# Moving the row-maximum work of the first two attention heads into the expert-value loop (tensor and vector engine schedules, PSUM slots, waits)

A Trainium2 kernel in raw Bass, reviewed for correctness before it was run.

## The reference

~~~python
import numpy as np
import jax
import jax.numpy as jnp
def _softmax(x, axis=-1):
    return jax.nn.softmax(x, axis=axis)
def _gelu(x):
    return jax.nn.gelu(x, approximate=True)
def _silu(x):
    return jax.nn.silu(x)
def _sigmoid(x):
    return jax.nn.sigmoid(x)
def _layernorm(x, axis=-1, eps=1e-05):
    m = jnp.mean(x, axis=axis, keepdims=True)
    v = jnp.var(x, axis=axis, keepdims=True)
    return (x - m) / jnp.sqrt(v + eps)
def _scatter_add(tgt, idx, src, axis=0):
    return tgt.at[idx].add(src)
def _segment_sum(src, seg, n):
    return jax.ops.segment_sum(src, seg, n)
kernel_name = 'mk_adaln_d1_jaxref_r8_c0910b'
def setup_inputs(seed: int=0):
    np.random.seed(seed)
    _w = jnp.asarray
    def _L0_attn_setup():
        import jax, jax.numpy as jnp
        import numpy as np
        NUM_HEADS = 16
        BASE = 10000.0
        def _rope(t, cos_t, sin_t):
            k_max = t.shape[-1] // 2
            tr = t.reshape(*t.shape[:-1], k_max, 2)
            x0, x1 = (tr[..., 0], tr[..., 1])
            out = jnp.stack([cos_t * x0 - sin_t * x1, sin_t * x0 + cos_t * x1], axis=-1)
            return out.reshape(t.shape)
        key = jax.random.key(seed)
        ks = jax.random.split(key, 5)
        b, n, c = (4, 512, 128)
        return {'x': jax.random.normal(ks[0], (b, n, c), jnp.float32), 'W_qk': jax.random.normal(ks[1], (2 * c, c), jnp.float32) * 0.02, 'b_qk': jax.random.normal(ks[2], (2 * c,), jnp.float32) * 0.02, 'lepe_w': jax.random.normal(ks[3], (c, 1, 3), jnp.float32) * 0.1, 'lepe_b': jax.random.normal(ks[4], (c,), jnp.float32) * 0.02}
    _L0_attn_in = _L0_attn_setup()
    def _L0_ffn_setup():
        import jax, jax.numpy as jnp
        import numpy as np
        B, N, DIM = (2, 256, 128)
        HEADS, DIM_HEAD, EXPERTS = (8, 64, 8)
        SCALE = DIM_HEAD ** (-0.5)
        key = jax.random.key(seed)
        ks = jax.random.split(key, 6)
        dim_inner = HEADS * DIM_HEAD
        return {'x': jax.random.normal(ks[0], (B, N, DIM), jnp.float32), 'w_q': jax.random.normal(ks[1], (DIM, dim_inner), jnp.float32) * 0.02, 'w_k': jax.random.normal(ks[2], (DIM, dim_inner), jnp.float32) * 0.02, 'w_gate': jax.random.normal(ks[3], (DIM, HEADS * EXPERTS), jnp.float32) * 0.02, 'value_experts': jax.random.normal(ks[4], (EXPERTS, HEADS, DIM, DIM_HEAD), jnp.float32) * 0.02, 'output_experts': jax.random.normal(ks[5], (EXPERTS, HEADS, DIM_HEAD, DIM), jnp.float32) * 0.02}
    _L0_ffn_in = _L0_ffn_setup()
    _L0_c = _w((lambda *s: np.random.randn(*s).astype(np.float32) * 0.05)(4, 128))
    _L0_wmod = _w((lambda *s: np.random.randn(*s).astype(np.float32) * 0.05)(128, 6 * 128) * 128 ** (-0.5))
    _d = {'L0_attn_x': _L0_attn_in['x'], 'L0_attn_W_qk': _L0_attn_in['W_qk'], 'L0_attn_b_qk': _L0_attn_in['b_qk'], 'L0_attn_lepe_w': _L0_attn_in['lepe_w'], 'L0_attn_lepe_b': _L0_attn_in['lepe_b'], 'L0_ffn_w_q': _L0_ffn_in['w_q'], 'L0_ffn_w_k': _L0_ffn_in['w_k'], 'L0_ffn_w_gate': _L0_ffn_in['w_gate'], 'L0_ffn_value_experts': _L0_ffn_in['value_experts'], 'L0_ffn_output_experts': _L0_ffn_in['output_experts'], 'L0_c': _L0_c, 'L0_wmod': _L0_wmod}
    _x0 = _d['L0_attn_x']
    _d['L0_attn_x'] = jax.random.normal(jax.random.fold_in(jax.random.key(seed), 1), (4, 1024, 128), dtype=_x0.dtype)
    del _x0
    return _d
def reference(L0_attn_x, L0_attn_W_qk, L0_attn_b_qk, L0_attn_lepe_w, L0_attn_lepe_b, L0_ffn_w_q, L0_ffn_w_k, L0_ffn_w_gate, L0_ffn_value_experts, L0_ffn_output_experts, L0_c, L0_wmod):
    def _L0_attn_ref(x, W_qk, b_qk, lepe_w, lepe_b):
        import jax, jax.numpy as jnp
        import numpy as np
        NUM_HEADS = 16
        BASE = 10000.0
        def _rope(t, cos_t, sin_t):
            k_max = t.shape[-1] // 2
            tr = t.reshape(*t.shape[:-1], k_max, 2)
            x0, x1 = (tr[..., 0], tr[..., 1])
            out = jnp.stack([cos_t * x0 - sin_t * x1, sin_t * x0 + cos_t * x1], axis=-1)
            return out.reshape(t.shape)
        b, n, c = x.shape
        h = NUM_HEADS
        d = c // h
        k_max = c // 2
        theta = 1.0 / BASE ** (jnp.arange(k_max, dtype=jnp.float32) / k_max)
        cos_t, sin_t = (jnp.cos(theta), jnp.sin(theta))
        qk = x @ W_qk.T + b_qk
        q = jax.nn.elu(qk[..., :c]) + 1.0
        k = jax.nn.elu(qk[..., c:]) + 1.0
        q_rope = _rope(q, cos_t, sin_t).reshape(b, n, h, d).transpose(0, 2, 1, 3)
        k_rope = _rope(k, cos_t, sin_t).reshape(b, n, h, d).transpose(0, 2, 1, 3)
        qh = q.reshape(b, n, h, d).transpose(0, 2, 1, 3)
        kh = k.reshape(b, n, h, d).transpose(0, 2, 1, 3)
        vh = x.reshape(b, n, h, d).transpose(0, 2, 1, 3)
        z = 1.0 / (jnp.einsum('bhnd,bhd->bhn', qh, kh.mean(axis=2)) + 1e-06)
        kv = jnp.einsum('bhnd,bhne->bhde', k_rope, vh) * (1.0 / n)
        attn = jnp.einsum('bhnd,bhde->bhne', q_rope, kv) * z[..., None]
        out = attn.transpose(0, 2, 1, 3).reshape(b, n, c)
        v_cn = x.transpose(0, 2, 1)
        pe = jax.lax.conv_general_dilated(v_cn, lepe_w, window_strides=(1,), padding=((1, 1),), feature_group_count=c, dimension_numbers=('NCH', 'OIH', 'NCH'))
        pe = pe + lepe_b[None, :, None]
        return out + pe.transpose(0, 2, 1)
    def _L0_ffn_ref(x, w_q, w_k, w_gate, value_experts, output_experts):
        import jax, jax.numpy as jnp
        import numpy as np
        B, N, DIM = (2, 256, 128)
        HEADS, DIM_HEAD, EXPERTS = (8, 64, 8)
        SCALE = DIM_HEAD ** (-0.5)
        b, n, _ = x.shape
        q = (x @ w_q).reshape(b, n, HEADS, DIM_HEAD).transpose(0, 2, 1, 3)
        k = (x @ w_k).reshape(b, n, HEADS, DIM_HEAD).transpose(0, 2, 1, 3)
        gates = jax.nn.sigmoid((x @ w_gate).reshape(b, n, HEADS, EXPERTS).transpose(0, 2, 1, 3))
        sel = jnp.argmax(gates, axis=-1)
        gm = jax.nn.one_hot(sel, EXPERTS, dtype=x.dtype) * gates
        values = jnp.einsum('bhne,ehdk,bnd->bhnk', gm, value_experts, x)
        sim = jnp.einsum('bhid,bhjd->bhij', q * SCALE, k)
        causal_mask = jnp.triu(jnp.ones((n, n), dtype=bool), 1)
        sim = jnp.where(causal_mask, jnp.finfo(sim.dtype).min, sim)
        attn = jax.nn.softmax(sim, axis=-1)
        out = jnp.einsum('bhij,bhjk->bhik', attn, values)
        out = jnp.einsum('bhne,ehkd,bhnk->bhnd', gm, output_experts, out)
        return out.sum(axis=1)
    x = L0_attn_x
    mod = (_silu(L0_c) @ L0_wmod).reshape(L0_c.shape[0], 6, 1, -1)
    sa, ca, ga, sb, cb, gb = (mod[:, 0], mod[:, 1], mod[:, 2], mod[:, 3], mod[:, 4], mod[:, 5])
    ga = (2 * (ga >= 0) - 1) * jnp.maximum(jnp.abs(ga), 0.25)
    gb = (2 * (gb >= 0) - 1) * jnp.maximum(jnp.abs(gb), 0.25)
    h = _layernorm(x, axis=-1) * (1 + ca) + sa
    x = x + ga * _L0_attn_ref(h, L0_attn_W_qk, L0_attn_b_qk, L0_attn_lepe_w, L0_attn_lepe_b)
    h = _layernorm(x, axis=-1) * (1 + cb) + sb
    x = x + gb * _L0_ffn_ref(h, L0_ffn_w_q, L0_ffn_w_k, L0_ffn_w_gate, L0_ffn_value_experts, L0_ffn_output_experts)
    return x
_drawn_inputs = setup_inputs
def setup_inputs(seed=0):
    import zlib
    import numpy as np
    out = dict(_drawn_inputs(seed))
    spreads = {}
    factors = {'L0_attn_W_qk': 8.0,
     'L0_attn_b_qk': 24.395,
     'L0_attn_lepe_b': 8.0,
     'L0_ffn_w_q': 8.0,
     'L0_ffn_w_k': 8.0,
     'L0_ffn_w_gate': 8.0,
     'L0_ffn_value_experts': 8.0,
     'L0_ffn_output_experts': 8.0}
    for name, (base, spread) in spreads.items():
        noise = np.random.default_rng([zlib.crc32(name.encode()), seed]).standard_normal(out[name].shape)
        drawn = base * np.exp(spread * noise) if base else spread * noise
        out[name] = jnp.asarray(drawn.astype(out[name].dtype))
    for name, factor in factors.items():
        out[name] = (out[name] * factor).astype(out[name].dtype)
    return out
~~~

## The kernel before

This version passed the check below.

Parts that the change does not touch are left out, as marked.

~~~python
from contextlib import ExitStack
import numpy as np
import concourse.bass as bass
from concourse import mybir
B, N, C = 4, 1024, 128
T = N // 128
LH = 16
LD = C // LH
H, K, E = 8, 64, 8
HP = H // 2
EC = E * K // 128
SCALE = float(K) ** -0.5
EPS = 1e-5
MASKED = -1e30
SATURATED = 17.0
MOD_SA, MOD_CA, MOD_GA, MOD_SB, MOD_CB, MOD_GB = range(6)
CONSTS = {"ident": C, "rot": C, "rot_t": C, "same_head": C, "head_of": LH, "rank": E, "expert_of": EC,
          "causal": 128, "causal_t": 128, "row_of": H * 128}
KEPT = 7
CONST_AT = {n: sum(list(CONSTS.values())[:i]) for i, n in enumerate(CONSTS)}
MAX_ORDER = [4, 0, 5, 1, 6, 2, 7, 3]
KEY_ORDER = [0, 4, 1, 5, 2, 6, 3, 7]
HEAD_ORDER = [(what, n) for what, ns in (
    ("max", (0, 1)), ("values", (0, 1)), ("score", (0,)), ("values", (2,)), ("score", (1,)),
    ("max", (2, 3)), ("score", (2,)), ("values", (3,)), ("score", (3,)),
    ("max", (4, 5)), ("values", (4,)), ("score", (4, 5)),
    ("max", (6, 7)), ("values", (5,)), ("score", (6, 7)), ("row", (0,)), ("values", (6, 7)),
) for n in ns]
PROJECTED = [2, 3, 5, 7, 8, 8, 8, 8, 8]
VALUES_MAX = [(t, e) for t in (5, 6) for e in (1, 3, 5, 7)]
P_AT = [128 * (T * j - j * (j - 1) // 2) for j in range(T + 1)]
SMALL_LOADS = 10
DVE_STEPS = 48
def adaln_block(nc, x, w_qk_t, b_q, b_k, lepe_w, lepe_b, w_q, w_k, w_gate, v_exp, o_exp, c_t, w_mod, consts, out):
    f32, bf16, u32, f32r = mybir.dt.float32, mybir.dt.bfloat16, mybir.dt.uint32, mybir.dt.float32r
    ALU, ACT, AX = mybir.AluOpType, mybir.ActivationFunctionType, mybir.AxisListType
    ctx = ExitStack()
    with ctx:
        def sb(name, shape, dt=f32):
            return ctx.enter_context(nc.sbuf_tensor(name, shape, dt))
        per_batch = {}
        def sem(name, per=0):
            made = ctx.enter_context(nc.semaphore(name))
            per_batch[id(made)] = per
            return made
        def own(h):
            return slice(K * (h % 2), K * (h % 2) + K)
        def other(h):
            return own(h + 1)
        def tiles(ap, w=C):
            return ap.rearrange("p (t c) -> p t c", c=w)
        small_loaded = sem("small_loaded")
        proj_loaded = sem("proj_loaded")
        silu_exp_ready = sem("silu_exp_ready")
        silu_ready = sem("silu_ready")
        mod_ps_ready = sem("mod_ps_ready")
        setup_ready = sem("setup_ready")
        wait_carried = sem("wait_carried")
        x_loaded = sem("x_loaded", 16)
        mod_picked = sem("mod_picked", 1)
        var_ready = sem("var_ready", 2)
        rstd_ready = sem("rstd_ready", 2)
        xn_ready = sem("xn_ready", 2 * T)
        xnT_ps = sem("xnT_ps", 2)
        hT_ready = sem("hT_ready", 1)
        h2T_ready = sem("h2T_ready", 1)
        hn_ps = sem("hn_ps", 1)
        hn_ready = sem("hn_ready", 1)
        q_ps = sem("q_ps", 1)
        k_ps = sem("k_ps", 1)
        qmin_ready = sem("qmin_ready", 1)
        kmin_ready = sem("kmin_ready", 1)
        qexp_ready = sem("qexp_ready", 1)
        kexp_ready = sem("kexp_ready", 1)
        qT_ready = sem("qT_ready", 1)
        k_ready = sem("k_ready", 1)
        conv_mid = sem("conv_mid", 1)
        conv_ready = sem("conv_ready", 1)
        kv_ps = sem("kv_ps", 1)
        kv_ready = sem("kv_ready", 1)
        kmean_ready = sem("kmean_ready", 1)
        rkv_ps = sem("rkv_ps", 1)
        rkv_ready = sem("rkv_ready", 1)
        rrkv_ps = sem("rrkv_ps", 1)
        rrkv_ready = sem("rrkv_ready", 1)
# ... lines 86 to 103 left out
        max_ps = sem("max_ps", T * H)
        max_ready = sem("max_ready", T * H)
        maxrow_ps = sem("maxrow_ps", H)
        maxrow_ready = sem("maxrow_ready", H)
        maxrow_in = sem("maxrow_in", 16 * H)
        q_hi_ready = sem("q_hi_ready", H)
# ... lines 110 to 134 left out
        def const(name, rows=128):
            at, tensor = CONST_AT[name], cst
            if at >= kept:
                at, tensor = at - kept, cst_once
            return tensor[0:rows, at:at + CONSTS[name]]
        ident = const("ident")
        wqk_sb = sb("wqk_sb", [C, 2 * C])
        bq_sb, bk_sb = sb("bq_sb", [C, 1]), sb("bk_sb", [1, C])
        bq1_sb = sb("bq1_sb", [C, 1])
        lw_sb, lb_sb = sb("lw_sb", [C, 3]), sb("lb_sb", [C, 1])
        wq_sb, wk_sb = sb("wq_sb", [C, H * K]), sb("wk_sb", [C, H * K])
        wg_sb = sb("wg_sb", [C, H * E])
        v_w = sb("v_w", [C, E, H * K])
        o_w = sb("o_w", [128, H * EC, C])
        cT_sb, sig_sb, silu_sb = sb("cT_sb", [C, B]), sb("sig_sb", [C, B]), sb("silu_sb", [C, B])
        mod_sb = sb("mod_sb", [C, 6, B])
        ga_row = sb("ga_row", [128, B, C])
        ident_b = sb("ident_b", [128, 128], bf16)
        causal_b, causal_tb = sb("causal_b", [128, 128], bf16), sb("causal_tb", [128, 128], bf16)
        row_of_b = sb("row_of_b", [H, H * 128], bf16)
        ones_sb = sb("ones_sb", [1, 128])
        half_sb = sb("half_sb", [128, T])
        x_sb, x1_sb = sb("x_sb", [128, T, C]), sb("x1_sb", [128, T, C])
        modb, gb_sb = sb("modb", [C, 6]), sb("gb_sb", [C, 1])
        stats, mv, ve = sb("stats", [128, T, 6]), sb("mv", [128, T, 2]), sb("ve", [128, T])
        rstd = sb("rstd", [128, T])
        p_sb = sb("p_sb", [128, 2, P_AT[T]])
        spare = p_sb[:, :, :].rearrange("p a n -> p (a n)")
        xn, att, x1_next = (tiles(spare[:, i * N:(i + 1) * N]) for i in range(3))
        conv, ke, qe, qT, kn = (spare[:, i * N:(i + 1) * N] for i in range(3, 8))
        lg, eq, mask = (spare[:, 4 * N + i * N // 2:4 * N + (i + 1) * N // 2].rearrange("p (t e) -> p t e", e=E)
                        for i in range(3))
        hT = sb("hT", [C, N + 2])
        h2T = sb("h2T", [C, N])
        selT = h2T[0:H, 0:N // 2].bitcast(bf16)
        v_sb = sb("v_sb", [128, T, H, K + 1])
        v_flat = v_sb[:, :, :, :].rearrange("p t h k -> p (t h k)")
        hn = v_flat[:, 0:T * (C + 1)].rearrange("p (t c) -> p t c", c=C + 1)
        yT, out_sb = v_flat[:, 2 * N:3 * N], tiles(v_flat[:, 3 * N:4 * N])
        o_sb = sb("o_sb", [128, T, H, K])
        qk = sb("qk", [128, 2, HP, N])
        q_hl, k_hh = sb("q_hl", [128, 3, N], f32r), sb("k_hh", [128, 3, N], f32r)
        q_hm, k_l1 = sb("q_hm", [128, 2, N], f32r), sb("k_l1", [128, 2, N], f32r)
        spread_all = qk[:, :, :, :].rearrange("p a h n -> p (a h) n")
        z, oT = spread_all[:, 0:4], spread_all[:, 4:8]
        wmod_sb, sign_sb = spread_all[:, 7, 0:6 * C], spread_all[:, 6, 0:B * C]
        cst_once = spread_all[:, 0:2, :].rearrange("p h n -> p (h n)")[:, 0:sum(CONSTS.values()) - kept]
        def wmod_view(m):
            return wmod_sb[:, m * C:(m + 1) * C]
        kv_sb, rkv_sb = sb("kv_sb", [C, C]), sb("rkv_sb", [C, C])
        kvz = sb("kvz", [C, C + LH])
        ksum = sb("ksum", [C, 1])
        den = sb("den", [128, T * LH])
        top, best, sel = sb("top", [128, T * H]), sb("best", [128, T * H]), sb("sel", [128, T * H])
        gate = sb("gate", [128, T * H])
        m8, mrow = sb("m8", [128, 2, T]), sb("mrow", [T, 2, 128], f32r)
        rden = sb("rden", [128, 2, 4])
        PS = ctx.enter_context(nc.psum_tensor("PS", [128, 8 * 512], f32))
        def bank(i, n=1):
            return PS[:, i * 512:(i + n) * 512]
        def max_slot(h, t):
            return bank(4 if h == 0 else 1, 2) if t >= 4 else bank(6 if h == 0 else 0)
        block = ctx.enter_context(nc.Block())
        class Counts:
            def __init__(self, eng, first=0):
                self.eng, self.held, self.start = eng, None, {}
                self.ahead = 0
                self.target = eng.alloc_register(f"{eng.engine.name}_target")
                for per in sorted({p for p in per_batch.values() if p}):
                    self.start[per] = eng.alloc_register(f"{eng.engine.name}_start_{per}")
                    eng.reg_mov(self.start[per], first * per)
            def __call__(self, sem, count):
                per = per_batch[id(sem)]
                count += any(sem is s for s in one_ahead.values()) + self.ahead * per
                assert count > 0
                if self.held != (per, count):
                    self.eng.reg_add(self.target, self.start[per], count)
                    self.held = (per, count)
                return self.target
            def next_batch(self):
                self.held = None
                for per, register in self.start.items():
                    self.eng.reg_add(register, register, per)
        @block.sync
        def _(sp):
            x_v = x.rearrange("b (t p) c -> b p t c", p=128)
            out_v = out.rearrange("b (t p) c -> b p t c", p=128)
            sp.dma_start(x_sb[:], x_v[0, :, :, :]).then_inc(x_loaded, 16)
            small = ((cT_sb[:], c_t), (wmod_sb, w_mod), (cst[:], consts[:, 0:kept]), (cst_once, consts[:, kept:]),
                     (wqk_sb[:], w_qk_t), (bq_sb[:], b_q), (bk_sb[:], b_k), (lw_sb[:], lepe_w), (lb_sb[:], lepe_b),
                     (wg_sb[:], w_gate))
            assert len(small) == SMALL_LOADS
            for dst, src in small:
                sp.dma_start(dst, src).then_inc(small_loaded, 16)
            for dst, src in ((wq_sb[:], w_q), (wk_sb[:], w_k), (v_w[:], v_exp), (o_w[:], o_exp)):
                sp.dma_start(dst, src).then_inc(proj_loaded, 16)
            upto = Counts(sp)
            sp.wait_ge(x1_ready, upto(x1_ready, 1))
            sp.dma_start(x_sb[:], x_v[1, :, :, :]).then_inc(x_loaded, 16)
            def batch(b, load_next):
                for h in range(H):
                    sp.wait_ge(maxrow_ready, upto(maxrow_ready, h + 1))
                    sp.dma_start(q_hm[other(h).start:other(h).start + 1, h % 2, :].bitcast(f32),
                                 mrow[:, h % 2, :].bitcast(f32)).then_inc(maxrow_in, 16)
                if load_next:
                    sp.wait_ge(x1_ready, upto(x1_ready, 2))
                    sp.dma_start(x_sb[:], x_v[b + 2, :, :, :]).then_inc(x_loaded, 16)
                sp.wait_ge(out_ready, upto(out_ready, 1))
                sp.dma_start(out_v[b, :, :, :], out_sb[:]).then_inc(out_stored, 16)
                upto.next_batch()
            with sp.Fori(0, B - 2) as b:
                batch(b, True)
            batch(B - 2, False)
            batch(B - 1, False)
            sp.wait_ge(out_stored, 16 * B + 1)
        @block.gpsimd
        def _(pool):
# ... lines 252 to 256 left out
            def lower_keys(h):
                if h >= 2:
                    pool.wait_ge(k_lo_ready, upto(k_lo_ready, h))
                    pool.wait_ge(score_ps, upto(score_ps, T * (h - 1)))
                else:
                    pool.wait_ge(val_ready, upto(val_ready, T if h else 6))
                pool.wait_ge(k_hi_ready, upto(k_hi_ready, h + 1))
                nc.gpsimd.tensor_tensor(k_l1[own(h), h % 2, :], qk[own(h), 1, h // 2, :],
# ... lines 265 to 297 left out
        def _(act):
# ... lines 299 to 329 left out
            def batch(last):
                def upper_parts(h, step):
# ... lines 332 to 336 left out
                    elif step == 1:
                        nc.scalar.activation(k_hh[own(h), h % 3, :], k, ACT.Copy).then_inc(k_hi_ready, 1)
                    else:
                        nc.scalar.activation(k_hh[other(h), h % 3, :], k, ACT.Copy).then_inc(k_hh_ready, 1)
                def projected(t):
# ... lines 342 to 361 left out
                for h in range(H):
                    if h >= 2:
                        act.wait_ge(av_ps, upto(av_ps, 2 * (h - 1)))
                    for n, j in enumerate(KEY_ORDER):
                        act.wait_ge(score_ps, upto(score_ps, T * h + n + 1))
                        src = bank(3, 2)[:, 128 * j:N] if j < 4 else bank(5)[:, 128 * (j - 4):512]
                        nc.scalar.activation(p_sb[:, h % 2, P_AT[j]:P_AT[j + 1]], src, ACT.Exp,
                                             scale=SCALE).then_inc(prob_ready, 1)
                        if n in (1, 3, 5) and h + 2 < H:
                            upper_parts(h + 2, n // 2)
                        if h == H - 1 and n == 1:
                            act.wait_ge(selT_ps, upto(selT_ps, 1))
                            nc.scalar.activation(selT[:], bank(0, 2)[0:H], ACT.Copy).then_inc(selT_ready, 1)
                for what in (double, 0), (double, 1), modulated, (double, 2), (double, 3), exp_keys, exp_queries, \
                        (double, 4), (double, 5), (double, 6), (double, 7), modulated_2:
                    if isinstance(what, tuple):
                        what[0](what[1])
                    elif not last:
                        upto.ahead = 1
                        what()
                        upto.ahead = 0
                act.wait_ge(z_used, upto(z_used, H * EC))
# ... lines 384 to 394 left out
        def _(dve):
# ... lines 396 to 428 left out
            def clamp(ap, sign):
                link0(v.tensor_scalar(sign, ap, 0.0, 2.0, ALU.is_ge, ALU.mult))
                link0(v.tensor_scalar(sign, sign, -1.0, None, ALU.add))
                link0(v.tensor_tensor(ap, ap, sign, ALU.mult))
                link0(v.tensor_scalar(ap, ap, 0.25, None, ALU.max))
                link0(v.tensor_tensor(ap, ap, sign, ALU.mult))
            clamp(mod_sb[:, MOD_GB, :], sign_sb[:, 0:B])
# ... lines 436 to 476 left out
            def keys():
                dve.wait_ge(kexp_ready, upto(kexp_ready, 1))
                v.scalar_tensor_tensor(kn, bank(6, 2), 1.0, ke, ALU.add, ALU.max).then_inc(k_ready, 1)
            def queries():
                dve.wait_ge(qexp_ready, upto(qexp_ready, 1))
                v.scalar_tensor_tensor(qT, bank(6, 2), bq1_sb[:], qe, ALU.add, ALU.max).then_inc(qT_ready, 1)
            def keys_values():
                dve.wait_ge(kv_ps, upto(kv_ps, 1))
# ... lines 485 to 498 left out
                dve.wait_ge(conv_mid, upto(conv_mid, 1))
                link(v.scalar_tensor_tensor(conv[:], hT[:, 0:N], lw_sb[:, 0:1], conv[:], ALU.mult, ALU.add))
                v.scalar_tensor_tensor(conv[:], hT[:, 2:N + 2], lw_sb[:, 2:3], conv[:],
                                                          ALU.mult, ALU.add).then_inc(conv_ready, 1)
            def attended():
                dve.wait_ge(att_ps, upto(att_ps, 1))
                att_h = att[:].rearrange("p t (h d) -> p (t h) d", d=LD)
                v.tensor_tensor(att_h, tiles(bank(6, 2), LD), den[:].unsqueeze(2).broadcast_to([128, T * LH, LD]),
                                ALU.mult).then_inc(att_ready, 1)
            def residual():
                dve.wait_ge(conv_ps, upto(conv_ps, 1))
                link(v.tensor_tensor(att[:], att[:], tiles(bank(6, 2)), ALU.add))
            def residual_2(nb):
                link(v.tensor_tensor(att[:], att[:], ga_row[:, bass.ds(nb, 1), :].broadcast_to([128, T, C]), ALU.mult))
            def residual_3():
                v.tensor_tensor(x1_next[:], att[:], x_sb[:], ALU.add).then_inc(x1_ready, 1)
            def residual_stats():
                dve.wait_ge(x1_ready, upto(x1_ready, 1))
                variances(x1_next)
            def second_norm():
                normalised(x1_next, 1)
            def batch(b, last):
                dve.wait_ge(logit_ps, upto(logit_ps, 1))
                link(v.tensor_scalar(lg[:], tiles(bank(2), E), SATURATED, None, ALU.min))
                v.tensor_reduce(top[:], lg[:], AX.X, ALU.max).then_inc(top_ready, 1)
                dve.wait_ge(top_ready, upto(top_ready, 1))
                link(v.tensor_tensor(eq[:], lg[:], top[:].unsqueeze(2).broadcast_to([128, T * H, E]), ALU.is_equal))
                link(v.tensor_tensor(eq[:], eq[:], const("rank").unsqueeze(1).broadcast_to([128, T * H, E]), ALU.mult))
                link(v.tensor_reduce(best[:], eq[:], AX.X, ALU.max))
                v.tensor_scalar(sel[:], best[:], -1.0, float(E), ALU.mult, ALU.add)
                link(v.tensor_tensor(mask[:], eq[:], best[:].unsqueeze(2).broadcast_to([128, T * H, E]), ALU.is_equal))
                dve.wait_ge(topexp_ready, upto(topexp_ready, 1))
                link(v.tensor_scalar(gate[:], gate[:], 1.0, None, ALU.add))
                v.reciprocal(gate[:], gate[:]).then_inc(gate_ready, 1)
                def maxima(h, ns):
                    for n in ns:
                        t = MAX_ORDER[n]
                        dve.wait_ge(max_ps, upto(max_ps, T * h + n + 1))
                        v.tensor_reduce(m8[:, h % 2, t:t + 1], max_slot(h, t)[:, 0:128 * (t + 1)], AX.X, ALU.max).then_inc(max_ready, 1)
                def max_row(h):
                    dve.wait_ge(maxrow_ps, upto(maxrow_ps, h + 1))
                    if h >= 2:
                        dve.wait_ge(maxrow_in, upto(maxrow_in, 16 * (h - 1)))
                    v.tensor_scalar(mrow[:, h % 2, :], max_slot(h, 0)[0:T, 0:128], -1.0, None,
                                                         ALU.mult).then_inc(maxrow_ready, 1)
                def lower_queries(h):
                    dve.wait_ge(q_hi_ready, upto(q_hi_ready, h + 1))
                    v.tensor_tensor(q_hl[other(h), h % 3, :], qk[own(h), 0, h // 2, :],
                                    q_hl[own(h), h % 3, :].bitcast(f32), ALU.subtract).then_inc(q_lo_ready, 1)
                def upper_queries(h):
                    if h >= 2:
                        dve.wait_ge(score_ps, upto(score_ps, T * (h - 1)))
                    v.tensor_copy(q_hm[own(h), h % 2, :], q_hl[own(h), h % 3, :].bitcast(f32)).then_inc(q_hm_ready, 1)
                for t in range(T):
                    dve.wait_ge(val_first, upto(val_first, t + 1))
                    for e in range(1, E):
                        dve.wait_ge(val_ps, upto(val_ps, E * t + e + 1))
                        dve.sem_inc(wait_carried, 1)
                        pick = mask[:, t * H:(t + 1) * H, e:e + 1].bitcast(u32).broadcast_to([128, H, K])
                        v.copy_predicated(v_sb[:, t, :, 0:K], pick, tiles(bank((E * t + e) % 4), K)).then_inc(val_picked, 1)
                        if (t, e) in VALUES_MAX:
                            maxima(0, (VALUES_MAX.index((t, e)),))
                        if (t, e) == (T - 1, 4):
                            max_row(0)
                        dve.wait_ge(val_picked, upto(val_picked, (E - 1) * t + e))
                    if t == 3:
                        lower_queries(0)
                        upper_queries(0)
                    if t == 4:
                        lower_queries(1)
                v.memset(v_sb[:, :, :, K:K + 1], 1.0).then_inc(mask_ready, 1)
                def heads_out(h, half):
                    dve.wait_ge(av_ps, upto(av_ps, 2 * h + half + 1))
                    src = bank(6 + half)[:, 0:4 * (K + 1)].rearrange("p (t k) -> p t k", k=K + 1)
                    link(v.reciprocal(rden[:, half, :], src[:, :, K]))
                    g = gate[:].rearrange("p (t h) -> p t h", h=H)[:, 4 * half:4 * half + 4, h]
                    link(v.tensor_tensor(rden[:, half, :], rden[:, half, :], g, ALU.mult))
                    v.tensor_tensor(o_sb[:, 4 * half:4 * half + 4, h, :], src[:, :, 0:K],
                                                    rden[:, half, :].unsqueeze(2).broadcast_to([128, 4, K]), ALU.mult).then_inc(o_ready, 1)
                for h in range(H):
                    if h + 1 < H:
                        maxima(h + 1, range(4))
                        upper_queries(h + 1)
                        maxima(h + 1, (4, 5))
                    if h == H - 1:
                        v.tensor_copy(gb_sb[:], modb[:, MOD_GB:MOD_GB + 1]).then_inc(gb_ready, 1)
                        dve.wait_ge(gb_ready, upto(gb_ready, 1))
                        if not last:
                            upto.ahead = 1
                            first_norm(b + 1)
                            upto.ahead = 0
                    if h >= 1:
                        heads_out(h - 1, 0)
                    if h + 1 < H:
                        maxima(h + 1, (6, 7))
                        max_row(h + 1)
                    if h + 2 < H:
                        lower_queries(h + 2)
                    if h >= 1:
                        heads_out(h - 1, 1)
                if not last:
                    upto.ahead = 1
                    first_norm_2()
                    upto.ahead = 0
                heads_out(H - 1, 0)
                between = {5: [h_natural], 8: [keys_min], 10: [keys], 11: [queries_min], 13: [queries],
                           14: [convolved], 16: [keys_values], 18: [rotated], 20: [rotated_back], 22: [attended],
                           23: [residual], 24: [lambda: residual_2(b + 1)], 25: [residual_3], 26: [residual_stats],
                           27: [second_norm]}
                for n in range(H * EC):
                    h, c = divmod(n, EC)
                    if c == 0:
                        dve.wait_ge(oT_ready, upto(oT_ready, h + 1))
                        dve.wait_ge(selB_ps, upto(selB_ps, h + 1))
                    if n >= 4:
                        dve.wait_ge(z_used, upto(z_used, n - 3))
                    v.scalar_tensor_tensor(z[:, n % 4, :], bank(4, 2), const("expert_of")[:, c:c + 1], oT[:, h % 4, :],
                                           ALU.is_equal, ALU.mult).then_inc(z_ready, 1)
                    if n == 2:
                        heads_out(H - 1, 1)
                    if not last:
                        upto.ahead = 1
                        for step in between.get(n, ()):
                            step()
                        upto.ahead = 0
                dve.wait_ge(y_ps, upto(y_ps, 1))
                dve.wait_ge(x1_kept, upto(x1_kept, 1))
                v.tensor_tensor(out_sb, x1_sb[:], tiles(bank(2, 2)), ALU.add).then_inc(out_ready, 1)
                if not last:
                    assert links[0] == DVE_STEPS, links[0]
                upto.next_batch()
            first_norm(0)
            first_norm_2()
            h_natural()
            keys_min()
            keys()
            queries_min()
            queries()
            keys_values()
            rotated()
            convolved()
            rotated_back()
            attended()
            residual()
            residual_2(0)
            residual_3()
            residual_stats()
            second_norm()
            base, links[0] = base + links[0], 0
# ... lines 648 to 652 left out
        def _(pe):
# ... lines 654 to 726 left out
            def batch(last_batch):
                def max_tile(h, n):
                    t = MAX_ORDER[n]
                    if n >= 2:
                        pe.wait_ge(max_ready, upto(max_ready, T * h + n - 1))
                    elif h:
                        pe.wait_ge(max_ready, upto(max_ready, T * h))
                        pe.wait_ge(maxrow_ready, upto(maxrow_ready, h))
                    dst = max_slot(h, t)
                    if n == 0:
# ... lines 737 to 743 left out
                    mm(dst[:, w - 128:w], ident_b[:], causal_b[:], start=False, stop=True,
                                       skip_group_check=True).then_inc(max_ps, 1)
                def max_row(h):
                    pe.wait_ge(max_ready, upto(max_ready, T * (h + 1)))
                    nc.tensor.transpose(max_slot(h, 0)[0:T, 0:128], m8[:, h % 2, :], ident).then_inc(maxrow_ps, 1)
                def score_tile(h, n):
                    j = KEY_ORDER[n]
                    if n >= 2:
                        pe.wait_ge(prob_ready, upto(prob_ready, T * h + n - 1))
                    else:
                        if h:
                            pe.wait_ge(prob_ready, upto(prob_ready, T * h))
                        pe.wait_ge(maxrow_in, upto(maxrow_in, 16 * (h + 1)))
                    dst, off = (bank(3, 2), 0) if j < 4 else (bank(5), 512)
                    if n == 0:
                        pe.wait_ge(q_hm_ready, upto(q_hm_ready, h + 1))
                        pe.wait_ge(k_lo_ready, upto(k_lo_ready, h + 1))
                    edge = max(512, 128 * (j + 1)) if j < 4 else N
                    spans = [(at, to) for at, to in ((128 * j, edge), (edge, N)) if at < to]
                    for k, q, start in ((k_hh[:, h % 3], q_hl[:, h % 3], True), (k_l1[:, h % 2], q_hm[:, h % 2], False)):
                        for at, to in spans:
                            last = mm(dst[:, at - off:to - off], k[:, j * 128:(j + 1) * 128], q[:, at:to], start=start,
                                      stop=True, skip_group_check=not start)
                    at = 128 * j
                    return mm(dst[:, at - off:at - off + 128], ident_b[:], causal_tb[:], start=False, stop=True,
                              skip_group_check=True)
                def av_tile(h, i):
                    need = 1 + max(KEY_ORDER.index(j) for j in range(i + 1))
                    pe.wait_ge(prob_ready, upto(prob_ready, T * h + need))
                    half = i // 4
                    if i % 4 == 0 and h:
                        pe.wait_ge(o_ready, upto(o_ready, 2 * (h - 1) + half + 1))
                    for j in range(i + 1):
                        at = P_AT[j] + 128 * (i - j)
                        last = mm(bank(6 + half)[:, (i % 4) * (K + 1):(i % 4 + 1) * (K + 1)],
                                  p_sb[:, h % 2, at:at + 128], v_sb[:, j, h, :], start=j == 0, stop=j == i)
                    if i % 4 == 3:
                        last.then_inc(av_ps, 1)
                pe.wait_ge(out_ready, upto(out_ready, 0))
                for t in range(T):
                    last = mm(bank(2)[:, t * H * E:(t + 1) * H * E], h2T[:, t * 128:(t + 1) * 128], wg_sb[:],
                              start=True, stop=True)
                last.then_inc(logit_ps, 1)
                for t in range(T):
                    for e in range(E):
                        n = E * t + e
                        if n == 2:
                            pe.wait_ge(top_ready, upto(top_ready, 1))
                        if n >= 4:
                            t4, e4 = divmod(n - 4, E)
                            if e4:
                                pe.wait_ge(val_picked, upto(val_picked, (E - 1) * t4 + e4))
                            else:
                                pe.wait_ge(val_first, upto(val_first, t4 + 1))
                        mm(bank(n % 4), h2T[:, t * 128:(t + 1) * 128], v_w[:, e, :],
                                          start=True, stop=True).then_inc(val_ps, 1)
                        if e == 1:
                            for n in range(*PROJECTED[t:t + 2]):
                                projection(n)
                        if (t, e) == VALUES_MAX[0]:
                            pe.wait_ge(proj_ready, upto(proj_ready, 2 * HP))
                        if (t, e) in VALUES_MAX:
                            max_tile(0, VALUES_MAX.index((t, e)))
                        if (t, e) == (T - 1, 3):
                            max_row(0)
                pe.wait_ge(val_picked, upto(val_picked, T * (E - 1)))
                pe.wait_ge(val_first, upto(val_first, T))
                pe.wait_ge(maxrow_ready, upto(maxrow_ready, 1))
                for h in range(H):
                    if h == 1:
                        pe.wait_ge(val_ready, upto(val_ready, T))
                        pe.wait_ge(mask_ready, upto(mask_ready, 1))
                    if h == H - 1:
                        pe.wait_ge(max_ready, upto(max_ready, T * H))
                        pe.wait_ge(maxrow_ready, upto(maxrow_ready, H))
                        transpose_tiles(0, lambda t: sel[:, t * H:(t + 1) * H], selT_ps, width=H)
                    for what, n in HEAD_ORDER:
                        if what == "max" and h + 1 < H:
                            max_tile(h + 1, n)
                        if what == "row" and h + 1 < H:
                            max_row(h + 1)
                        if what == "score" and h < H:
                            score_tile(h, n).then_inc(score_ps, 1)
                        if what == "values" and h >= 1:
                            av_tile(h - 1, n)
                def turn_pair(h):
                    if h:
                        pe.wait_ge(oT_ready, upto(oT_ready, h))
                    pe.wait_ge(o_ready, upto(o_ready, 2 * (h + 2)))
                    transpose_tiles(2, lambda t: o_sb[:, t, h:h + 2, :].rearrange("p h k -> p (h k)"), oT_ps)
                def spread_experts(h):
                    if h:
                        pe.wait_ge(z_ready, upto(z_ready, EC * h))
                    for i in range(2):
                        last = mm(bank(4 + i), row_of_b[:, h * 128:(h + 1) * 128], selT[:, i * 512:(i + 1) * 512],
                                  start=True, stop=True)
                    last.then_inc(selB_ps, 1)
                pe.wait_ge(prob_ready, upto(prob_ready, T * H))
                turn_pair(0)
                pe.wait_ge(selT_ready, upto(selT_ready, 1))
                spread_experts(0)
                for n in range(4):
                    av_tile(H - 1, n)
                if not last_batch:
                    upto.ahead = 1
                    x_turned()
                    upto.ahead = 0
                for n in range(4, T):
                    av_tile(H - 1, n)
                between = {1: h_turned, 4: keys, 7: queries, 11: keys_values, 13: rotated,
                           15: rotated_back, 18: attended, 20: conv_turned, 27: x1_turned}
                for n in range(H * EC):
                    h, c = divmod(n, EC)
                    pe.wait_ge(z_ready, upto(z_ready, n + 1))
                    if not last_batch and n == 0:
                        upto.ahead = 1
                        pe.wait_ge(hT_ready, upto(hT_ready, 1))
                        upto.ahead = 0
                    for i in range(2):
                        last = mm(bank(i), o_w[:, n, :], z[:, n % 4, i * 512:(i + 1) * 512],
                                  start=n == 0, stop=n == H * EC - 1)
                    last.then_inc(z_used, 1)
                    if c == 2 and h % 2 == 0 and h + 2 < H:
                        turn_pair(h + 2)
                    if c == 0 and h + 1 < H:
                        spread_experts(h + 1)
                    if n == 1:
                        pe.wait_ge(o_ready, upto(o_ready, 2 * H))
                    if not last_batch and n in between:
                        upto.ahead = 1
                        between[n]()
                        upto.ahead = 0
                if not last_batch:
                    upto.ahead = 1
                    pe.wait_ge(h2T_ready, upto(h2T_ready, 1))
# ... lines 879 to 897 left out
def constants():
# ... lines 899 to 914 left out
    }
    return np.concatenate([np.asarray(parts[n], np.float32) for n in CONSTS], axis=1)
def kernel(L0_attn_x, L0_attn_W_qk, L0_attn_b_qk, L0_attn_lepe_w, L0_attn_lepe_b, L0_ffn_w_q, L0_ffn_w_k,
           L0_ffn_w_gate, L0_ffn_value_experts, L0_ffn_output_experts, L0_c, L0_wmod):
# ... lines 919 to 934 left out
    aps = {n: nc.dram_tensor(n, a.shape, mybir.dt.from_np(a.dtype), kind="ExternalInput").ap()
           for n, a in arrays.items()}
    out = nc.dram_tensor("out", (B, N, C), mybir.dt.float32, kind="ExternalOutput").ap()
    adaln_block(nc, out=out, **aps)
    return run_bass_kernel_spmd(nc, [arrays], core_ids=[0]).results[0]["out"]
~~~

## The change

The expert-value loop leaves PSUM banks 4 to 6 free once the projections are done. The change uses them to compute the score maxima of heads 0 and 1 there, instead of head 0 only. `VALUES_MAX` now maps a value step to a (head, tile) pair and `VALUES_ROW` places the two maximum-row transposes. `max_slot` gives head 1 the same banks as head 0, the lower and upper query parts move one tile earlier, and the head loop computes maxima only from head 2 on. The aim is to shorten the start of the score phase.

~~~diff
--- before.py
+++ after.py
@@ -26,9 +26,10 @@
     ("max", (4, 5)), ("values", (4,)), ("score", (4, 5)),
     ("max", (6, 7)), ("values", (5,)), ("score", (6, 7)), ("row", (0,)), ("values", (6, 7)),
 ) for n in ns]
 PROJECTED = [2, 3, 5, 7, 8, 8, 8, 8, 8]
-VALUES_MAX = [(t, e) for t in (5, 6) for e in (1, 3, 5, 7)]
+VALUES_MAX = {(4 + 2 * h + n // 4, 2 * (n % 4) + (h == 0)): (h, n) for h in range(2) for n in range(T)}
+VALUES_ROW = {(6, 1): 0, (7, 7): 1}
 P_AT = [128 * (T * j - j * (j - 1) // 2) for j in range(T + 1)]
 SMALL_LOADS = 10
 DVE_STEPS = 48
 def adaln_block(nc, x, w_qk_t, b_q, b_k, lepe_w, lepe_b, w_q, w_k, w_gate, v_exp, o_exp, c_t, w_mod, consts, out):
@@ -192,9 +193,9 @@
         PS = ctx.enter_context(nc.psum_tensor("PS", [128, 8 * 512], f32))
         def bank(i, n=1):
             return PS[:, i * 512:(i + n) * 512]
         def max_slot(h, t):
-            return bank(4 if h == 0 else 1, 2) if t >= 4 else bank(6 if h == 0 else 0)
+            return bank(4 if h < 2 else 1, 2) if t >= 4 else bank(6 if h < 2 else 0)
         block = ctx.enter_context(nc.Block())
         class Counts:
             def __init__(self, eng, first=0):
                 self.eng, self.held, self.start = eng, None, {}
@@ -550,22 +551,24 @@
                         dve.wait_ge(score_ps, upto(score_ps, T * (h - 1)))
                     v.tensor_copy(q_hm[own(h), h % 2, :], q_hl[own(h), h % 3, :].bitcast(f32)).then_inc(q_hm_ready, 1)
                 for t in range(T):
                     dve.wait_ge(val_first, upto(val_first, t + 1))
+                    if (t, 0) in VALUES_MAX:
+                        maxima(VALUES_MAX[t, 0][0], (VALUES_MAX[t, 0][1],))
                     for e in range(1, E):
                         dve.wait_ge(val_ps, upto(val_ps, E * t + e + 1))
                         dve.sem_inc(wait_carried, 1)
                         pick = mask[:, t * H:(t + 1) * H, e:e + 1].bitcast(u32).broadcast_to([128, H, K])
                         v.copy_predicated(v_sb[:, t, :, 0:K], pick, tiles(bank((E * t + e) % 4), K)).then_inc(val_picked, 1)
                         if (t, e) in VALUES_MAX:
-                            maxima(0, (VALUES_MAX.index((t, e)),))
-                        if (t, e) == (T - 1, 4):
-                            max_row(0)
+                            maxima(VALUES_MAX[t, e][0], (VALUES_MAX[t, e][1],))
                         dve.wait_ge(val_picked, upto(val_picked, (E - 1) * t + e))
-                    if t == 3:
+                        if (t, e) in VALUES_ROW:
+                            max_row(VALUES_ROW[t, e])
+                    if t == 2:
                         lower_queries(0)
                         upper_queries(0)
-                    if t == 4:
+                    if t == 3:
                         lower_queries(1)
                 v.memset(v_sb[:, :, :, K:K + 1], 1.0).then_inc(mask_ready, 1)
                 def heads_out(h, half):
                     dve.wait_ge(av_ps, upto(av_ps, 2 * h + half + 1))
@@ -575,11 +578,13 @@
                     link(v.tensor_tensor(rden[:, half, :], rden[:, half, :], g, ALU.mult))
                     v.tensor_tensor(o_sb[:, 4 * half:4 * half + 4, h, :], src[:, :, 0:K],
                                                     rden[:, half, :].unsqueeze(2).broadcast_to([128, 4, K]), ALU.mult).then_inc(o_ready, 1)
                 for h in range(H):
+                    if 2 <= h + 1 < H:
+                        maxima(h + 1, range(4))
                     if h + 1 < H:
-                        maxima(h + 1, range(4))
                         upper_queries(h + 1)
+                    if 2 <= h + 1 < H:
                         maxima(h + 1, (4, 5))
                     if h == H - 1:
                         v.tensor_copy(gb_sb[:], modb[:, MOD_GB:MOD_GB + 1]).then_inc(gb_ready, 1)
                         dve.wait_ge(gb_ready, upto(gb_ready, 1))
@@ -588,9 +593,9 @@
                             first_norm(b + 1)
                             upto.ahead = 0
                     if h >= 1:
                         heads_out(h - 1, 0)
-                    if h + 1 < H:
+                    if 2 <= h + 1 < H:
                         maxima(h + 1, (6, 7))
                         max_row(h + 1)
                     if h + 2 < H:
                         lower_queries(h + 2)
@@ -799,29 +804,30 @@
                                           start=True, stop=True).then_inc(val_ps, 1)
                         if e == 1:
                             for n in range(*PROJECTED[t:t + 2]):
                                 projection(n)
-                        if (t, e) == VALUES_MAX[0]:
+                        if VALUES_MAX.get((t, e)) == (0, 0):
                             pe.wait_ge(proj_ready, upto(proj_ready, 2 * HP))
                         if (t, e) in VALUES_MAX:
-                            max_tile(0, VALUES_MAX.index((t, e)))
-                        if (t, e) == (T - 1, 3):
-                            max_row(0)
+                            max_tile(*VALUES_MAX[t, e])
+                        if (t, e) in VALUES_ROW:
+                            max_row(VALUES_ROW[t, e])
                 pe.wait_ge(val_picked, upto(val_picked, T * (E - 1)))
                 pe.wait_ge(val_first, upto(val_first, T))
-                pe.wait_ge(maxrow_ready, upto(maxrow_ready, 1))
+                pe.wait_ge(max_ready, upto(max_ready, 2 * T))
                 for h in range(H):
                     if h == 1:
                         pe.wait_ge(val_ready, upto(val_ready, T))
                         pe.wait_ge(mask_ready, upto(mask_ready, 1))
+                        pe.wait_ge(maxrow_ready, upto(maxrow_ready, 2))
                     if h == H - 1:
                         pe.wait_ge(max_ready, upto(max_ready, T * H))
                         pe.wait_ge(maxrow_ready, upto(maxrow_ready, H))
                         transpose_tiles(0, lambda t: sel[:, t * H:(t + 1) * H], selT_ps, width=H)
                     for what, n in HEAD_ORDER:
-                        if what == "max" and h + 1 < H:
+                        if what == "max" and 2 <= h + 1 < H:
                             max_tile(h + 1, n)
-                        if what == "row" and h + 1 < H:
+                        if what == "row" and 2 <= h + 1 < H:
                             max_row(h + 1)
                         if what == "score" and h < H:
                             score_tile(h, n).then_inc(score_ps, 1)
                         if what == "values" and h >= 1:
~~~

## The check

The check is the build for the chip, then a run in the instruction-level simulator with its race detector on. The run must end, and the outputs must be finite and agree with the reference within bounds. The ways it can end:

A. it passes
B. a data race: two accesses to the same memory (SBUF, PSUM or DRAM) that nothing orders, a PSUM bank conflict among them
C. a semaphore race: a wait that different increments can meet, or an increment or clear that is not ordered with a wait and can change what the wait sees
D. deadlock or hang: instructions wait on each other for ever, whether the build finds the cycle, the simulator stops, or the run times out
E. NaN or inf turns up in an output or on the way
F. wrong values: finite, but they differ from the reference by more than the check allows
G. a read of memory that was never written or still holds another tile's data, or an access out of bounds
H. the build refuses the kernel: no space, an operand or instruction that the hardware rules do not allow, or a check of the builder such as low-precision accumulation
I. the chip stops the program with an error

## The review, before the run

**Schedule in numbers.** `VALUES_MAX` puts head 0 at (4,1), (4,3), … (5,7). Head 1 goes at (6,0), (6,2), (6,4), (6,6), (7,0), … (7,6). `VALUES_ROW` puts row 0 at (6,1) and row 1 at (7,7). Both engines use these tables.

**Head 0 maxima.** For n >= 2, `max_tile` waits for `T * h + n - 1`, which is the read of the previous tile in the same slot. Even n use banks 4–5 and odd n use bank 6. Value matmuls use banks 0–3, so the two do not overlap. The last projection is issued at (3,1), and the `proj_ready` wait for `2 * HP` now stands at (4,1), before the first write to banks 4–6. DVE reaches count 8 of `max_ready` at (5,7). This is safe.

**Crossing from head 0 to head 1: the place to trust least.** At step (6,0) PE issues the value matmul and then calls `max_tile(1, 0)`. That function is unchanged. For n < 2 and h > 0 it runs `pe.wait_ge(max_ready, upto(max_ready, T * h))` and then `pe.wait_ge(maxrow_ready, upto(maxrow_ready, h))`.

- With h = 1 the first wait needs 8 and is met.
- The second needs one `maxrow_ready` increment in this batch.
- Only DVE's `max_row(0)` gives that increment, after `dve.wait_ge(maxrow_ps, upto(maxrow_ps, h + 1))`.
- `maxrow_ps` comes from PE's own `max_row(0)` transpose, which `VALUES_ROW` places at (6,1), one step later in PE's program.

PE therefore waits for the result of an instruction that it has not yet issued.

DVE cannot break this. At t = 6 it passes `val_first`, then the new call before the `e` loop runs `maxima(1, (0,))`. That waits for `max_ps` at T + 0 + 1 = 9, but PE has sent only 8. DVE's `max_row(0)` comes after its step (6,1).

The one-ahead offset in `Counts` cannot rescue the wait, because it only raises the target. In the first batch there is no surplus from an earlier batch. The skill page "Trainium Architecture — The Big Picture" says each engine runs its own stream and synchronises only through semaphores, so nothing else advances PE.

By slots, tile n = 0 of head 1 (banks 4–5) does not need the row, and only n = 1 (bank 6, at (6,2)) does. The placement at (6,1) fits that view, but the wait covers both tiles. In the old code head 1 began after the value loop, with row 0 already issued at (7,3), so the wait was harmless.

**Earlier query parts.** `lower_queries(0)` at the end of t = 2 waits for `q_hi_ready`. ACT's schedule there is not shown. PE can still issue values of t = 3 after all picks of t = 2, so ACT can run ahead. A stall there would also be a hang.

**Later parts, if reached.**
- Row 1 at (7,7) follows the last head 1 maximum at (7,6), so `max_ready` 16 is attainable.
- Scores of head 0 write banks 3–5. The new `max_ready` wait for `2 * T` and the `val_picked` wait cover them.
- Attention values write banks 6–7 from h = 1, behind the new `maxrow_ready` wait for 2.
- Head 2 maxima take banks 0–2 after the value waits.
- Each batch still makes 64 maxima and 8 rows, so the semaphore totals hold.
- `mrow` and `q_hm` alternate on `h % 2`, and the row DMA writes partitions of `other(h)`, apart from `upper_queries`.

**Numerics.** Arithmetic, dtypes and shapes are unchanged. The subtracted maxima come from the same products.

**Chances.** A 2, B 2, C 1, D 93, E 0, F 1, G 0, H 1, I 0.

Forecast: D

## The result

The version deadlocked.

~~~text
DeadlockException: Deadlock detected!
simulate(): machine quiescent with 8 timeline(s) still parked — deadlock:
  core 0 I-1690: parked on SemWait { wait: SyncWait { sync_type: semaphore, id: 152, ant_name: Some("max_ps"), wait_mode: sem_ge_reg, wait_value: None, wait_reg: Some("DVE_DVE_target") }, receive_overhead_ns: 7 }
  core 0 I-1691: parked on DeviceAcquire { device: Engine { engine: DVE, component: WAIT_STAGE }, role: OTHER, parts: DeviceParts { mask: 65535, mode: 0 } }
  core 0 I-265: parked on SemWait { wait: SyncWait { sync_type: semaphore, id: 150, ant_name: Some("val_picked"), wait_mode: sem_ge_reg, wait_value: None, wait_reg: Some("Pool_Pool_target") }, receive_overhead_ns: 35 }
  core 0 I-266: parked on DeviceAcquire { device: Engine { engine: Pool, component: WAIT_STAGE }, role: OTHER, parts: DeviceParts { mask: 65535, mode: 0 } }
  core 0 I-3718: parked on SemWait { wait: SyncWait { sync_type: semaphore, id: 155, ant_name: Some("maxrow_ready"), wait_mode: sem_ge_reg, wait_value: None, wait_reg: Some("PE_PE_target") }, receive_overhead_ns: 12 }
  core 0 I-511: parked on SemWait { wait: SyncWait { sync_type: semaphore, id: 148, ant_name: Some("val_ps"), wait_mode: sem_ge_reg, wait_value: None, wait_reg: Some("Activation_Activation_target") }, receive_overhead_ns: 8 }
  core 0 I-512: parked on DeviceAcquire { device: Engine { engine: Activation, component: WAIT_STAGE }, role: OTHER, parts: DeviceParts { mask: 65535, mode: 0 } }
  core 0 I-87: parked on SemWait { wait: SyncWait { sync_type: semaphore, id: 155, ant_name: Some("maxrow_ready"), wait_mode: sem_ge_reg, wait_value: None, wait_reg: Some("SP_SP_target") }, receive_overhead_ns: 0 }
  Core 0: PE waits for DVE, DVE waits for PE.
  The program has branches, so an instruction said to be still to come may never run.
  Core 0: PE is stuck at I-3718 (RegisterAlu, just before kernel.py:748): maxrow_ready (Sem155) is 0 and must be >= 1. DVE I-1699 (TensorScalarPtr, kernel.py:543) would add 1, but comes 6 instructions after I-1690, where DVE is stuck; 15 more instructions would add to it.
  Core 0: DVE is stuck at I-1690 (TensorReduce, kernel.py:538): max_ps (Sem152) is 8 and must be >= 9. PE I-3639 (Matmult, kernel.py:749) adds 1 on each pass of its loop, and PE is stuck in that loop at I-3718; 127 more instructions would add to it.
  Core 0: ACT is stuck at I-511 (Activation, kernel.py:353): val_ps (Sem148) is 49 and must be >= 57. PE I-3512 (Matmult, kernel.py:803) adds 1 on each pass of its loop, and PE is stuck in that loop at I-3718; 127 more instructions would add to it.
[cut]
~~~

## The repair

A later version passed the same check. Against the failing version:

~~~diff
--- before.py
+++ after.py
@@ -21,20 +21,22 @@
 MAX_ORDER = [4, 0, 5, 1, 6, 2, 7, 3]
 KEY_ORDER = [0, 4, 1, 5, 2, 6, 3, 7]
 HEAD_ORDER = [(what, n) for what, ns in (
     ("max", (0, 1)), ("values", (0, 1)), ("score", (0,)), ("values", (2,)), ("score", (1,)),
     ("max", (2, 3)), ("score", (2,)), ("values", (3,)), ("score", (3,)),
     ("max", (4, 5)), ("values", (4,)), ("score", (4, 5)),
     ("max", (6, 7)), ("values", (5,)), ("score", (6, 7)), ("row", (0,)), ("values", (6, 7)),
 ) for n in ns]
 PROJECTED = [2, 3, 5, 7, 8, 8, 8, 8, 8]
-VALUES_MAX = {(4 + 2 * h + n // 4, 2 * (n % 4) + (h == 0)): (h, n) for h in range(2) for n in range(T)}
-VALUES_ROW = {(6, 1): 0, (7, 7): 1}
+VALUES_MAX = {(t, e): (h, n) for h, at in enumerate(
+    (((4, 0), (4, 2), (4, 4), (4, 6), (5, 0), (5, 2), (5, 4), (5, 6)),
+     ((6, 1), (6, 3), (6, 5), (6, 7), (7, 1), (7, 2), (7, 4), (7, 5)))) for n, (t, e) in enumerate(at)}
+VALUES_ROW = {(6, 0): 0, (7, 7): 1}
 P_AT = [128 * (T * j - j * (j - 1) // 2) for j in range(T + 1)]
 SMALL_LOADS = 10
 DVE_STEPS = 48
 def adaln_block(nc, x, w_qk_t, b_q, b_k, lepe_w, lepe_b, w_q, w_k, w_gate, v_exp, o_exp, c_t, w_mod, consts, out):
     f32, bf16, u32, f32r = mybir.dt.float32, mybir.dt.bfloat16, mybir.dt.uint32, mybir.dt.float32r
     ALU, ACT, AX = mybir.AluOpType, mybir.ActivationFunctionType, mybir.AxisListType
     ctx = ExitStack()
     with ctx:
         def sb(name, shape, dt=f32):
@@ -548,18 +550,20 @@
                                     q_hl[own(h), h % 3, :].bitcast(f32), ALU.subtract).then_inc(q_lo_ready, 1)
                 def upper_queries(h):
                     if h >= 2:
                         dve.wait_ge(score_ps, upto(score_ps, T * (h - 1)))
                     v.tensor_copy(q_hm[own(h), h % 2, :], q_hl[own(h), h % 3, :].bitcast(f32)).then_inc(q_hm_ready, 1)
                 for t in range(T):
                     dve.wait_ge(val_first, upto(val_first, t + 1))
                     if (t, 0) in VALUES_MAX:
                         maxima(VALUES_MAX[t, 0][0], (VALUES_MAX[t, 0][1],))
+                    if (t, 0) in VALUES_ROW:
+                        max_row(VALUES_ROW[t, 0])
                     for e in range(1, E):
                         dve.wait_ge(val_ps, upto(val_ps, E * t + e + 1))
                         dve.sem_inc(wait_carried, 1)
                         pick = mask[:, t * H:(t + 1) * H, e:e + 1].bitcast(u32).broadcast_to([128, H, K])
                         v.copy_predicated(v_sb[:, t, :, 0:K], pick, tiles(bank((E * t + e) % 4), K)).then_inc(val_picked, 1)
                         if (t, e) in VALUES_MAX:
                             maxima(VALUES_MAX[t, e][0], (VALUES_MAX[t, e][1],))
                         dve.wait_ge(val_picked, upto(val_picked, (E - 1) * t + e))
                         if (t, e) in VALUES_ROW:
@@ -744,18 +748,20 @@
                     q = q_hl[:, h % 3, t * 128:(t + 1) * 128]
                     w = 128 * (t + 1)
                     for at in range(0, w, 512):
                         to = min(at + 512, w)
                         mm(dst[:, at:to], q, k_hh[:, h % 3, at:to], start=True, stop=True)
                     mm(dst[:, w - 128:w], ident_b[:], causal_b[:], start=False, stop=True,
                                        skip_group_check=True).then_inc(max_ps, 1)
                 def max_row(h):
                     pe.wait_ge(max_ready, upto(max_ready, T * (h + 1)))
+                    if h == 1:
+                        pe.wait_ge(maxrow_in, upto(maxrow_in, 16))
                     nc.tensor.transpose(max_slot(h, 0)[0:T, 0:128], m8[:, h % 2, :], ident).then_inc(maxrow_ps, 1)
                 def score_tile(h, n):
                     j = KEY_ORDER[n]
                     if n >= 2:
                         pe.wait_ge(prob_ready, upto(prob_ready, T * h + n - 1))
                     else:
                         if h:
                             pe.wait_ge(prob_ready, upto(prob_ready, T * h))
                         pe.wait_ge(maxrow_in, upto(maxrow_in, 16 * (h + 1)))
~~~

## Which parts matter

Each of these was run through the same check:

- only the part of the repair at lines 30 to 31 (from `VALUES_MAX = {(4 + 2 * h + n // 4, 2 * (n % 4) + (h == 0)): (h, n) for`) of the failing version: deadlocked, as before
- only the part of the repair at lines 557 to 557 (from `for e in range(1, E):`) of the failing version: deadlocked, as before
- only the part of the repair at lines 753 to 753 (from `nc.tensor.transpose(max_slot(h, 0)[0:T, 0:128], m8[:, h % 2, :], ident`) of the failing version: deadlocked, as before
- the repair without its part at lines 30 to 31 (from `VALUES_MAX = {(4 + 2 * h + n // 4, 2 * (n % 4) + (h == 0)): (h, n) for`) of the failing version: deadlocked, as before
- the repair without its part at lines 557 to 557 (from `for e in range(1, E):`) of the failing version: deadlocked, as before
- the repair without its part at lines 753 to 753 (from `nc.tensor.transpose(max_slot(h, 0)[0:T, 0:128], m8[:, h % 2, :], ident`) of the failing version: failed with a semaphore race ("SemaphoreRace: SP (I-90) increments semaphore 156:maxrow_in from 16 to 32 and is not ordered after PE (I-3816)'s wait for it >= 16, which can be met by SP (I-87) (incremented it to 16) and also by this update: on hardware the wait may pass after either.")

## Why

**The cycle.** The change puts head 1's first maximum tile at (6,0) in `VALUES_MAX` and head 0's row at (6,1) in `VALUES_ROW`. The table and an unchanged wait in `max_tile` disagree:

`elif h:` … `pe.wait_ge(max_ready, upto(max_ready, T * h))` and `pe.wait_ge(maxrow_ready, upto(maxrow_ready, h))`

PE order at t = 6:
1. At (6,0), the value matmul raises `val_ps` to 8 · 6 + 1 = 49, the value in the message.
2. Still at (6,0), `max_tile(1, 0)` waits for `max_ready` >= 8, which can be met, then for `maxrow_ready` >= 1.
3. At (6,1), later in PE's program, `max_row(0)` issues the transpose that increments `maxrow_ps`.

DVE order at t = 6:
1. After `val_first`, before the `e` loop, `maxima(1, (0,))` waits for `max_ps` >= T + 0 + 1 = 9.
2. After the pick of (6,1), `max_row(0)` waits for `maxrow_ps` and then increments `maxrow_ready`.

PE stands at its step 2, and the increment it needs is DVE's step 2. DVE stands at its step 1, and the increment it needs is the end of PE's step 2. The message gives the same pair: `maxrow_ready` is 0 and must be >= 1; `max_ps` is 8 and must be >= 9. Even past DVE's step 1, DVE's `max_row(0)` would need a transpose that PE has not yet issued. ACT is waiting downstream: it needs `val_ps` 57 = 8 · 7 + 1, and PE has stopped at 49. The zero count puts this in the first batch.

In the earlier code `max_tile(1, 0)` ran after the value loop, when row 0 had already been issued at (7,3). The same wait was met there.

**What cures the deadlock.** Two parts are needed together.
- The new tables (lines 30 to 31) put row 0 at (6,0) and head 1's first tile at (6,1).
- The DVE lines before `for e in range(1, E):` call `max_row` at (t, 0). The `e` loop starts at 1, so without them DVE never handles (6,0): PE's transpose happens, but `maxrow_ready` stays at 0.

Each of these alone deadlocked, and the repair without either one deadlocked. Together they remove the cycle rather than hide it.

**What the third part cures.** The wait `pe.wait_ge(maxrow_in, upto(maxrow_in, 16))` in `max_row(1)` does nothing for the deadlock: alone it still deadlocked. Without it the rest of the repair failed with a semaphore race on `maxrow_in`.

The cause is the same move of head 1's row. Before, PE reached row 1 only after `score_tile(0, 0)` had waited for `maxrow_in` >= 16. With row 1 at (7,7), SP can issue the second row DMA, whose only wait is `maxrow_ready`, before that wait. Either DMA's increments could then satisfy it. The added wait makes row 1's transpose follow the first DMA's full count. Row 1's transpose leads to `maxrow_ready` 2, which releases the second DMA, so the two DMAs are now ordered.

The failing version also has row 1 at (7,7) with no such wait, so by its code the race is latent behind the deadlock. It was never reached there.

**Not settled.** No run separates the new places of head 0's tiles, or of head 1's later tiles, from the order of row 0 before head 1's first tile. By the code only that order matters for the cycle. Waiting for `maxrow_ready` only before the tile that uses bank 6 would be another way to break the cycle (not run).

## On a chip

It would hang on a chip too: the code has PE and DVE each waiting on an increment that comes later in the other's stream, and the Trainium skill's "Debugging Trainium Hangs" lists an unsatisfiable set of semaphore waits as a cause of kernel hangs. Without the deadlock, the race behind it could also occur there, because "DMA: Bandwidth & Descriptors" says two DMAs in flight on one semaphore can satisfy a wait before the first has fully landed.

## The review in hindsight

The review was right, and for the reason the run shows. The deciding step was to open the unchanged `max_tile` and place both engines in order: "PE therefore waits for the result of an instruction that it has not yet issued", with DVE held at `max_ps` 9 while 8 had been sent. The tool printed the same numbers.

It has one real flaw, in the parts behind the deadlock. "Each batch still makes 64 maxima and 8 rows, so the semaphore totals hold" checks totals, not order. The one percent for C was no fault, since the deadlock comes first. Row 1 had moved ahead of the scores of head 0. SP's loop waits only for `maxrow_ready` before each row DMA, and `score_tile(0, 0)` waits for `maxrow_in` >= 16 only after the value loop. Those lines show two DMAs on one semaphore that nothing keeps apart, which is the race in the run without the third part of the repair.

## What to carry to other kernels

When work is moved earlier in a schedule, reread the unchanged helpers it calls: a wait that was always met in the old place may now precede the instruction that leads to its increment. List the waits and increments of both engines in program order at the seam between two heads or tiles, and check that every step in a table has a handler on each engine. Then ask which waits the old position implied between successive DMAs on one semaphore; matching totals do not show that a wait can be met only by the intended DMA.
